# A change to a kernel

A Trainium2 kernel in raw Bass. Each change is traced through the code before it is run; then its result is given, and at the end why.

## The inputs

From the reference program:

~~~python
kernel_name = 'mk_gps_d1_gnn_r8_0906a6'
~~~

The reference program's inputs, by name, type and shape:

~~~text
x: float32 [12500, 256]
src: int32 [212500]
dst: int32 [212500]
L0_gnn_W1: float32 [256, 128]
L0_gnn_b1: float32 [128]
L0_gnn_W2: float32 [128, 256]
L0_gnn_b2: float32 [256]
L0_mix_W_qk: float32 [2, 256, 256]
L0_mix_b_qk: float32 [2, 256]
L0_mix_W_v: float32 [256, 256]
L0_mix_b_v: float32 [256]
L0_mix_gamma: float32 [256]
L0_mix_beta: float32 [256]
L0_ffn_attention_mask: float32 [8, 1, 1, 512]
L0_ffn_wr: float32 [256, 1]
L0_ffn_br: float32 [1]
L0_ffn_w1: float32 [256, 1024]
L0_ffn_b1: float32 [1024]
L0_ffn_w2: float32 [1024, 256]
L0_ffn_b2: float32 [256]
~~~

## The kernel

This version passes the check below. Parts that the changes do not touch are left out, as marked.

~~~python
import concourse.bass as bass
from concourse import mybir
from contextlib import ExitStack
import math
def gps_layer_kernel(nc, x, src, dst, W1, b1, W2, b2, W_qk, b_qk, W_v, b_v, gamma, beta, attention_mask, wr, br,
                     w1, fb1, w2, fb2, out):
    f32, bf16, i32, i16 = mybir.dt.float32, mybir.dt.bfloat16, mybir.dt.int32, mybir.dt.int16
    ALU, ACT, AX = mybir.AluOpType, mybir.ActivationFunctionType, mybir.AxisListType
    ds = bass.ds
    P = 128
    N, D = x.shape
    F = W1.shape[1]
    HID = w1.shape[1]
    E = src.shape[0]
    TILES = math.ceil(N / P)
    LAST = N - (TILES - 1) * P
    KD, KH = D // P, HID // P
    HALF = 8
    PAIR = 2 * HALF
    PAIRS = 4 * math.ceil(math.ceil(E / (PAIR * P)) / 4)
# ... lines 21 to 42 left out
    with ctx:
# ... lines 44 to 49 left out
        xs = sb("xs", [P, TILES, D])
# ... lines 51 to 57 left out
        rstd = sb("rstd", [P, TILES])
        nmr = sb("nmr", [P, TILES])
# ... lines 60 to 74 left out
        sm = sb("sm", [P, 64])
# ... lines 76 to 78 left out
        def carve(*dims, dt=f32, start=None):
            if start is not None:
                at[0] = start
            n = math.prod(dims)
            words = n if dt != bf16 else n // 2
            v = arena[:, at[0]:at[0] + words]
            at[0] += words
            assert at[0] <= ARENA, at[0]
            if dt != f32:
                v = v.bitcast(dt)
            names = " ".join("abcd"[:len(dims)])
            sizes = {"abcd"[i]: dims[i] for i in range(len(dims))}
            return v if len(dims) == 1 else v.rearrange(f"p ({names}) -> p {names}", **sizes)
        oh_r = carve(OH_BUFS, UNIT * PAIR, SUB, dt=bf16, start=0)
        oh_q = carve(OH_BUFS, UNIT * PAIR, SUBS * WIN, dt=bf16)
        wide_r = carve(2, HALF, SUB, dt=bf16, start=0)
        wide_q = carve(2, HALF, SUBS * TILES, dt=bf16)
        r_of = carve(CHUNKS)
        q_of = carve(CHUNKS)
        q_rel = carve(CHUNKS)
        xnA = carve(XN_BUFS, D)
        xTA = carve(2, D)
        zeros_b = carve(SUBS * (TILES + WIN), dt=bf16)
        cols_row = carve(PAIRS // UNIT)[0:1, :].bitcast(i32)
        ones_row = carve(P)[0:1, :]
        statsA = carve(GROUP, 6)
        mean2, ssq, dif = carve(GROUP), carve(GROUP), carve(GROUP)
        iota_n = carve(P)
        assert at[0] <= ARENA - PAIRS - SUBS * TILES
        ring = carve(2 * PAIR, F, start=0)
        S = carve(2, HALF, P)
        after_S = at[0]
        Wk = carve(KD, D)
# ... lines 112 to 118 stand in the diff
        Gs = carve(KD, D)
        GT = carve(KD, D)
        lam = carve(KD, D)
        bvrow = carve(D)
        bqb = carve(KD, P)
        fw1 = carve(KD, HID, start=after_S)
        fw2 = carve(KH, D)
        xnD = gW1[:, :, :].rearrange("p k f -> p (k f)")
        x1 = carve(D)
        ln = carve(D)
        base = carve(D)
        aggs = carve(F)
        H = carve(KH, P)
        T3 = H[:, KH - 3:KH, :]
        ones_m = carve(P, start=0)
        lower = carve(P)
        gt = carve(TILES)
        eq = carve(TILES)
        colsum = carve(TILES)
        BITS = 3
        CAND = (1 << BITS) - 1
        ROUNDS = [(b, min(BITS, 31 - b)) for b in range(0, 31, BITS)][::-1]
        part = carve(CAND)
        cand = carve(CAND)
        steps_of = carve(len(ROUNDS), CAND)
        reach = carve(CAND, TILES)
        ws = carve(TILES)
        before = carve(TILES)
        selw = carve(TILES)
        zer = carve(TILES)
        selection_end = at[0]
        accf = acc[:, 0:TILES, :].rearrange("p t f -> p (t f)")
        src_rows_i = accf[:, 0:ROW].bitcast(i32)
        src_rows = accf[:, ROW:2 * ROW]
        dst_rows_i = accf[:, 2 * ROW:3 * ROW].bitcast(i32)
        dst_rows = accf[:, 3 * ROW:4 * ROW]
        HG = GROUP // 2
        STEPS = TILES // HG
        acc_slots = TILES * F // (HG * D)
        arena_slots = (ARENA - selection_end) // (HG * D)
        SLOTS = acc_slots + arena_slots
        in_acc = accf.rearrange("p (s j d) -> p s j d", s=acc_slots, j=HG)
        in_arena = arena[:, ARENA - arena_slots * HG * D:ARENA].rearrange("p (s j d) -> p s j d", s=arena_slots, j=HG)
        slots = [in_acc[:, i] for i in range(acc_slots)] + [in_arena[:, i] for i in range(arena_slots)]
        rng = sm[:, 0:4]
        rrow = accf[0:1, 4 * ROW:4 * ROW + 26 * PAIRS].rearrange("p (r n) -> p r n", r=13)
        low_row = rrow[:, 5, PAIRS:2 * PAIRS]
        low_of = carve(PAIRS, start=ARENA - PAIRS)
        steps32 = carve(SUBS * TILES, start=ARENA - PAIRS - SUBS * TILES)
        stats = sb("stats", [P, 6])
        stats2 = sb("stats2", [P, 2, 6])
        mv = sb("mv", [P, 2])
        bank = [ctx.enter_context(nc.psum_tensor(f"bank{i}", [P, 512], f32)) for i in range(8)]
        visit_sum = [bank[0], bank[1]]
        pT, pK, pE, pG = bank[2], bank[3], bank[4], bank[5]
        pY1, pY = bank[3], bank[4]
        pH = [bank[5], bank[6]]
        pDeg = bank[7]
        ramp2 = bank[7][:, 0:2 * P]
        s_tail_zero = sem("x_tail_zeroed")
        s_xtail = sem("x_tail_loaded")
        s_x = [sem(f"x_group_loaded{g}") for g in range(GROUPS)]
        s_pad = sem("edge_padding_set")
        s_dst = sem("dst_rows_loaded")
        s_src = sem("src_rows_loaded")
        s_w1 = sem("W1_loaded")
        s_small = sem("small_inputs_loaded")
        s_const = sem("constants_made")
# ... lines 187 to 228 left out
        s_mxn = sem("mix_xn_ready")
# ... lines 230 to 233 left out
        s_mb = sem("mix_bias_ready")
        s_mE = sem("mix_exps_ready")
        s_mET = sem("mix_exps_transposed")
        s_mEe = sem("mix_exps_evacuated")
        s_mG = sem("mix_sums_ready")
        s_mu = sem("mix_sums_added")
        s_mch2 = sem("mix_sum_chain")
# ... lines 241 to 279 left out
        def control_words(engine_type, g, first, n):
            _, words = nc.values_load_multi_w_load_instructions(
                ctl[0:1, ds(g, 1), first:first + n].rearrange("p a c -> p (a c)"), engines=[engine_type], min_val=0,
# ... lines 283 to 292 left out
        def extra_steps(eng, engine_type, g, word):
            begin = nc.values_load(ctl[0:1, ds(g, 1), 3:4].rearrange("p a c -> p (a c)"), engines=[engine_type],
# ... lines 295 to 299 left out
        def _(sp):
# ... lines 301 to 309 left out
            def load_x(g):
                tiles = slice(g * GROUP, min((g + 1) * GROUP, TILES - 1))
                sp.dma_start(xs[:, tiles, :], x_tiles[:, tiles, :]).then_inc(s_x[g], 16)
# ... lines 313 to 318 left out
            sp.dma_start(xs[0:LAST, TILES - 1, :], x[(TILES - 1) * P:N, :]).then_inc(s_xtail, 16)
# ... lines 320 to 331 left out
            with sp.Fori(0, GROUPS) as g:
                sp.wait_ge(s_scaled, g + 1)
                sp.dma_start(table_t[0][:, ds(g * GROUP, GROUP), :], acc[:, ds(g * GROUP, GROUP), :]).then_inc(s_tab1, 16)
            with sp.Fori(0, TILES) as t:
                sp.wait_ge(s_fin, t + 1)
                sp.dma_start(table_t[1][:, ds(t, 1), :], acc[:, ds(t, 1), :]).then_inc(s_tab2, 16)
# ... lines 338 to 340 left out
            sp.sem_inc(s_basew, 16)
            with sp.Fori(0, TILES) as t:
                sp.wait_ge(s_base, t + 1)
                sp.dma_start(base_t[:, ds(t, 1), :], base.rearrange("p (a d) -> p a d", a=1)).then_inc(s_basew, 16)
# ... lines 345 to 352 left out
            for j in range(STEPS):
# ... lines 354 to 357 left out
                else:
                    sp.dma_start(out_t[:, j * HG:TILES - 1, :], slots[j % SLOTS][:, 0:HG - 1, :])\
                      .then_inc(s_to[j % SLOTS], 16)
                    sp.dma_start(out[(TILES - 1) * P:N, :], slots[j % SLOTS][0:LAST, HG - 1, :])\
# ... lines 362 to 368 left out
        def _(pool):
            pool.memset(dst_rows_i[0:PAIRS, EDGES_IN_LAST:ROW], PAD_NODE).then_inc(s_pad, 1)
            pool.memset(src_rows_i[0:PAIRS, EDGES_IN_LAST:ROW], 0).then_inc(s_pad, 1)
            pool.memset(xs[:, TILES - 1, :], 0.0).then_inc(s_tail_zero, 1)
# ... lines 373 to 387 left out
            def xn_of_group(g, first):
                pool.wait_ge(s_rstd, g + 1)
                for j in range(0, GROUP, 2):
                    n = g * GROUP + j
                    if not (first and j < XN_BUFS):
                        pool.wait_ge(s_TA, n - (1 if j < 2 else XN_BUFS - 1))
                    pool.tensor_tensor(xnA[:, j % XN_BUFS, :], xs[:, ds(n, 1), :].rearrange("p a d -> p (a d)"),
                                       bc(rstd[:, ds(n, 1)], [P, D]), ALU.mult).then_inc(s_xrA, 1)
                    pool.wait_ge(s_xrA, g * (GROUP // 2) + (j // 2 + 1))
                    pool.tensor_tensor(xnA[:, j % XN_BUFS, :], xnA[:, j % XN_BUFS, :], bc(nmr[:, ds(n, 1)], [P, D]),
                                       ALU.add).then_inc(s_xnA[0], 1)
            xn_of_group(0, True)
            with pool.Fori(1, GROUPS) as g:
                xn_of_group(g, False)
            sets = PAIRS // SETS
            def next_indices(gg):
                pool.tensor_copy(idx_now[:, gg % 2, :], src_idx[:, gg * SETS * PAIR:(gg + 1) * SETS * PAIR])\
                    .then_inc(s_idx, 1)
            def gather_layer(layer):
                for gg in range(sets):
                    pool.wait_ge(s_idx, layer * sets + gg + 1)
                    for i in range(SETS):
                        for h in range(2):
                            pool.wait_ge(s_sum[layer][h], gg * SETS + i + 1)
                            quarter = 2 * (i % 2) + h
                            for k in range(HALF):
                                c = i * PAIR + h * HALF + k
                                pool.indirect_dma_start(
                                    ring[:, quarter * HALF + k, :], None, table[layer],
                                    bass.IndirectOffsetOnAxis(ap=idx_now[:, gg % 2, c:c + 1], axis=0),
                                ).then_inc(s_gath[quarter][k // 2], 16)
                        if i == 1 and gg + 1 < sets:
                            next_indices(gg + 1)
# ... lines 421 to 428 left out
        def _(act):
# ... lines 430 to 437 left out
            def tile_a(g, j, first):
                n = g * GROUP + j
                if not (first and j < XN_BUFS):
                    act.wait_ge(s_TA, n - (1 if j < 2 else XN_BUFS - 1))
                act.activation(xnA[:, j % XN_BUFS, :], xs[:, ds(n, 1), :].rearrange("p a d -> p (a d)"), ACT.Identity,
                               bias=nmr[:, ds(n, 1)], scale=rstd[:, ds(n, 1)]).then_inc(s_xnA[1], 1)
            def tile_b(g, j, first):
                n = g * GROUP + j
                act.wait_ge(s_TA, n + 1)
                if not (first and j < 2):
                    act.wait_ge(s_hA, n - 1)
                act.activation(xTA[:, j % 2, :], bank[2 + j % 2][:, 0:D], ACT.Copy).then_inc(s_TAe, 1)
            def tile_c(g, j):
                n = g * GROUP + j
                act.wait_ge(s_hA, n + 1)
                act.activation(acc[:, ds(n, 1), :].rearrange("p a d -> p (a d)"), bank[4 + j % 2][:, 0:F],
                               ACT.Copy).then_inc(s_hAe, 1)
            def deviations(g):
                act.wait_ge(s_mvA, g + 1)
                act.activation(rstd[:, ds(g * GROUP, GROUP)], ssq, ACT.Sqrt, bias=epscol[:, 0:1],
                               scale=1.0 / D).then_inc(s_sdA, 1)
            def group(g, first, last):
                act.wait_ge(s_rstd, g + 1)
                for j in range(GROUP + 1):
                    if j < GROUP and j % 2 == 0:
                        tile_a(g, j + 1, first)
                    if j < GROUP:
                        tile_b(g, j, first)
                    if j >= 1:
                        tile_c(g, j - 1)
                    if j == GROUP // 3 and not last:
                        deviations(g + 1)
            deviations(0)
            group(0, True, False)
            with act.Fori(1, DEG_GROUPS) as g:
                group(g, False, False)
            act.wait_ge(s_deg, 1)
            for j in range(SUBS):
                last = act.activation(dinv[j * SUB:(j + 1) * SUB, :], pDeg[0:SUB, j:SUBS * TILES:SUBS], ACT.Sqrt, bias=1.0)
            last.then_inc(s_sq, 1)
            with act.Fori(DEG_GROUPS, GROUPS - 1) as g:
                group(g, False, False)
            group(GROUPS - 1, False, True)
            act.wait_ge(s_small, 16 * 11)
            act.wait_ge(s_tab1, 16 * GROUPS)
            act.dma_start(Wk, W_qk[1].rearrange("(k p) e -> p k e", p=P)).then_inc(s_mz, 16)
            act.dma_start(Wq, W_qk[0].rearrange("(k p) e -> p k e", p=P)).then_inc(s_mz, 16)
# ... lines 485 to 493 stand in the diff
                act.activation(sm[:, 22:24], sm[:, 20:22], ACT.Exp)
                for k in range(KD):
                    last = act.activation(ET[:, k, 0:n], pK[:, k * P:k * P + n], ACT.Exp, bias=sm[:, 24 + k:25 + k],
                                          accum_out=sm[:, 26 + k:27 + k])
                last.then_inc(s_mE, 1)
                act.wait_ge(s_mET, t + 1)
                act.activation(En.rearrange("p k n -> p (k n)"), pE[:, 0:D], ACT.Copy).then_inc(s_mEe, 1)
            with act.Fori(0, TILES - 1) as t:
                mix(t, P)
            mix(TILES - 1, LAST)
            for i, (dsts, srcs) in enumerate(((GT, pT), (WqT, pK))):
                act.wait_ge(s_m1, i + 1)
                act.activation(dsts.rearrange("p k d -> p (k d)"), srcs[:, :], ACT.Copy).then_inc(s_m2, 1)
            act.wait_ge(s_m3, 2)
            act.activation(sm[:, 34:36], sm[:, 32:34], ACT.Sqrt, bias=epscol[:, 0:1]).then_inc(s_m2, 1)
            act.wait_ge(s_m1, 4)
            act.activation(Pmix[:, :, :].rearrange("p k d -> p (k d)"), pG[:, :], ACT.Copy).then_inc(s_m2, 1)
            act.wait_ge(s_mixed, 1)
            with act.Fori(0, TILES) as t:
                act.activation(xnD, xs[:, ds(t, 1), :].rearrange("p a d -> p (a d)"), ACT.Identity,
                               bias=nmr[:, ds(t, 1)], scale=rstd[:, ds(t, 1)]).then_inc(s_dxn, 1)
                act.wait_ge(s_dT, t + 1)
                act.activation(T3.rearrange("p k n -> p (k n)"), pT[:, 0:3 * P], ACT.Copy).then_inc(s_dTe, 1)
                act.wait_ge(s_var, t + 1)
                act.activation(sm[:, 40:41], mv[:, 1:2], ACT.Sqrt, bias=epscol[:, 0:1]).then_inc(s_sd, 1)
                act.wait_ge(s_lT, t + 1)
                act.activation(T3[:, 0:KD, :].rearrange("p k n -> p (k n)"), pT[:, 0:D], ACT.Copy).then_inc(s_lTe, 1)
                for half in range(2):
                    act.wait_ge(s_h, t * 2 + (half + 1))
                    for k in range(half * (KH // 2), (half + 1) * (KH // 2)):
                        last = act.activation(H[:, k, :], pH[half][:, (k % 4) * P:(k % 4 + 1) * P],
                                              ACT.Gelu_apprx_tanh, bias=fb1col[:, k:k + 1])
                    last.then_inc(s_H, 1)
        @block.tensor
        def _(pe):
# ... lines 529 to 552 left out
            def transposes_a(g, j, first):
                n = g * GROUP + j
                pe.wait_ge(s_xnA[j % 2], g * (GROUP // 2) + (j // 2 + 1))
                if not (first and j < 2):
# ... lines 557 to 561 left out
            def h1_a(g, j, first):
                n = g * GROUP + j
                pe.wait_ge(s_TAe, n + 1)
                if not (first and j < 2):
# ... lines 566 to 570 left out
            def first_columns(g):
                _, words = nc.values_load_multi_w_load_instructions(
                    cols_row[0:1, ds(g * UNITS, UNITS)], engines=[mybir.EngineType.PE], min_val=0,
                    max_val=(1 << 31) - 1)
                cols = []
                for w in words:
                    w = pe.snap(w)
                    for col in (w & 0xFFFF, w >> 16):
                        cols.append(pe.snap(nc.s_assert_within(
                            pe.snap(col), 0, SUBS * (TILES - 1),
                            skip_runtime_bounds_check_because="the kernel's own table of columns holds no other")))
                return cols
            def degrees_of_unit(g, i, cols):
                pe.wait_ge(s_oh, g * UNITS + (i + 1))
                windows_of = [pDeg[0:SUB, ds(cols[i * UNIT + k], SUBS * WIN)] for k in range(UNIT)]
# ... lines 586 to 589 left out
            def group(g, first, windows):
                for j in range(GROUP + 1):
                    if j < GROUP:
                        transposes_a(g, j, first)
                    if windows and j == 0:
                        cols = first_columns(g)
                    if j >= 1:
                        h1_a(g, j - 1, first)
                    if windows and j > GROUP - UNITS:
                        degrees_of_unit(g, j - 1 - (GROUP - UNITS), cols)
            def degrees_in_full(gg, first, last_gg):
                for par in range(2):
                    pe.wait_ge(s_oh, gg * 2 + par + 1)
                    for c in range(HALF):
                        last = nc.tensor.matmul(pDeg[0:SUB, 0:SUBS * TILES], wide_r[:, par, c, :], wide_q[:, par, c, :],
                                                start=(first and par == 0 and c == 0),
                                                stop=(last_gg and par == 1 and c == HALF - 1))
# ... lines 607 to 609 left out
            with pe.If(span < WIN):
                nc.tensor.matmul(pDeg[0:SUB, 0:SUBS * (TILES + WIN)], zeros_b[:, 0:SUB], zeros_b, start=True, stop=False)
                group(0, True, True)
                with pe.Fori(1, DEG_GROUPS) as g:
# ... lines 614 to 616 left out
            with pe.Else():
                group(0, True, False)
                with pe.Fori(1, DEG_GROUPS) as g:
                    group(g, False, False)
                degrees_in_full(0, True, False)
                with pe.Fori(1, PAIRS - 1) as gg:
                    degrees_in_full(gg, False, False)
                degrees_in_full(PAIRS - 1, False, True)
                pe.wait_ge(s_ohu, 2 * PAIRS)
                pe.sem_inc(s_deg, 1)
            with pe.Fori(DEG_GROUPS, GROUPS) as g:
                group(g, False, False)
            def sum_half(h, quarter, gg1, before):
                for k in range(HALF):
                    if k in before:
                        before[k]()
                    if k % 2 == 0:
                        pe.wait_ge(s_gath[quarter][k // 2], gg1)
                    last = nc.tensor.matmul(visit_sum[h][:, 0:F], S[:, h, k, :], ring[:, quarter * HALF + k, :],
                                            start=(k == 0), stop=(k == HALF - 1))
                return last
            def visit(layer, gg1, g1, quarter, before):
                h = quarter % 2
                pe.wait_ge(s_S[layer][h], g1)
                sum_half(h, quarter, gg1, before).then_inc(s_sum[layer][h], 1)
            def extra_visits(layer, gg1, g, par, word):
                with pe.If(word > 0):
                    for h, (begin, windows) in enumerate(extra_steps(pe, mybir.EngineType.PE, g, word)):
                        with pe.Fori(0, windows) as i:
                            pe.wait_ge(s_xS[layer], begin + i + 1)
# ... lines 647 to 653 stand in the diff
                last.then_inc(s_mT, 1)
            def mix_keys(t, e):
                if e == 0:
                    pe.wait_ge(s_mTe, t + 1)
                for k in range(KD):
                    last = nc.tensor.matmul(pK[:, e * P:(e + 1) * P], Wk[:, k, e * P:(e + 1) * P], xT[:, k, :],
                                            start=(k == 0), stop=(k == KD - 1))
                if e == KD - 1:
                    last.then_inc(s_mK, 1)
            def mix_2(t):
                pe.wait_ge(s_mE, t + 1)
# ... lines 665 to 696 stand in the diff
                    last = nc.tensor.transpose(pT[:, k * D + c * P:k * D + (c + 1) * P], Gs[:, c, k * P:(k + 1) * P],
                                               ident[:, :])
            last.then_inc(s_m1, 1)
            for c in range(KD):
                for k in range(KD):
                    last = nc.tensor.transpose(pK[:, c * D + k * P:c * D + (k + 1) * P], Wq[:, k, c * P:(c + 1) * P],
                                               ident[:, :])
            last.then_inc(s_m1, 1)
            pe.wait_ge(s_m2, 1)
            for c in range(KD):
                for k in range(KD):
# ... lines 708 to 715 stand in the diff
                    last = nc.tensor.matmul(pG[:, k * D:(k + 1) * D], WqT[:, c, k * P:(k + 1) * P], lam[:, c, :],
                                            start=(c == 0), stop=(c == KD - 1))
            last.then_inc(s_m1, 1)
            for c in range(KD):
                last = nc.tensor.matmul(pT[:, 0:D], bqb[:, c, :], lam[:, c, :], start=(c == 0), stop=(c == KD - 1))
# ... lines 721 to 727 stand in the diff
                pe.wait_ge(s_dxn, t + 1)
                pe.wait_ge(s_aggs, t + 1)
                nc.tensor.transpose(pT[:, 0:P], aggs, ident[:, :])
                for k in range(KD):
                    last = nc.tensor.transpose(pT[:, (k + 1) * P:(k + 2) * P], xnD[:, k * P:(k + 1) * P], ident[:, :])
                last.then_inc(s_dT, 1)
            def ff_mixed(t):
                pe.wait_ge(s_dTe, t + 1)
                nc.tensor.matmul(pY1[:, 0:D], T3[:, 0, :], gW2[:, :], start=True, stop=False)
                for k in range(KD):
                    last = nc.tensor.matmul(pY1[:, 0:D], T3[:, k + 1, :], Pmix[:, k, :], start=False,
                                            stop=(k == KD - 1))
                last.then_inc(s_y1, 1)
            def ff_2(t):
                pe.wait_ge(s_ln, t + 1)
                for k in range(KD):
                    last = nc.tensor.transpose(pT[:, k * P:(k + 1) * P], ln[:, k * P:(k + 1) * P], ident[:, :])
                last.then_inc(s_lT, 1)
            def ff_hidden(t, half):
                if half == 0:
# ... lines 748 to 761 left out
            with pe.Fori(0, PAIRS // 2) as gg:
                for par in range(2):
                    g = gg * 2 + par
                    gg1 = pe.snap(gg * 32 + (32 + 32 * (PAIRS // 2)))
                    g1 = pe.snap(g + 1)
                    flags, extra = control_words(mybir.EngineType.PE, g, 1, 2)
                    (t0, f0), (t1, f1) = (stage(pe, flags, k) for k in range(2))
                    extra_visits(1, gg1, g, par, extra)
# ... lines 770 to 772 left out
                    visit(1, gg1, g1, 2 * par,
                          {1: lambda: of_tile(f1, ff_3, t1, 0), 4: lambda: of_tile(f1, ff_3, t1, 1),
                           6: lambda: of_tile(f0, ff_1, t0)})
                    visit(1, gg1, g1, 2 * par + 1,
# ... lines 777 to 784 left out
            with pe.Fori(tend, TILES) as t:
# ... lines 786 to 800 left out
        def _(dve):
# ... lines 802 to 815 left out
            def stats_of_group(g):
# ... lines 817 to 819 left out
                for j in range(GROUP):
                    last = dve.bn_stats(statsA[:, j, :],
                                        xs[:, ds(g * GROUP + j, 1), :].rearrange("p a d -> p (a d)"))
# ... lines 823 to 829 left out
                dve.scalar_tensor_tensor(dif, dif, float(D) / 4, dif, ALU.mult, ALU.mult)\
# ... lines 831 to 833 left out
            def scales_of_group(g):
                dve.wait_ge(s_sdA, g + 1)
                gs = ds(g * GROUP, GROUP)
                dve.reciprocal(rstd[:, gs], rstd[:, gs]).then_inc(s_rcpA, 1)
                dve.wait_ge(s_rcpA, g + 1)
                dve.scalar_tensor_tensor(nmr[:, gs], mean2, -0.5, rstd[:, gs],
                                         ALU.mult, ALU.mult).then_inc(s_rstd, 1)
# ... lines 841 to 865 left out
            link(dve.tensor_scalar(low_row, m_r, float(SUBS), None, ALU.mult))
            dve.sem_inc(s_zero, 1)
            low2 = low_row.rearrange("p (u k) -> p u k", k=UNIT)
            dve.scalar_tensor_tensor(cols_row, low2[:, :, 1], 65536.0, low2[:, :, 0], ALU.mult, ALU.add)
# ... lines 870 to 872 left out
            dve.sem_inc(s_win, 1)
# ... lines 874 to 888 left out
            def one_hots(kinds, cols, chunks):
                for to, of, width in kinds:
                    last = dve.tensor_tensor(
                        to, bc(steps32[:, 0:width].rearrange("p (a n) -> p a n", a=1), [P, chunks, width]),
                        bc(of[:, cols].rearrange("p (c a) -> p c a", a=1), [P, chunks, width]), ALU.is_equal)
                last.then_inc(s_oh, 1)
            def unit(g, i, first):
                if not (first and i < OH_BUFS):
                    dve.wait_ge(s_ohu, g * UNITS + (i if i == 0 else i - 3))
                one_hots(((oh_r[:, i % OH_BUFS], r_of, SUB), (oh_q[:, i % OH_BUFS], q_rel, SUBS * WIN)),
                         ds((g * UNITS + i) * (UNIT * PAIR), UNIT * PAIR), UNIT * PAIR)
            def in_full(gg, first):
                for par in range(2):
                    if not first:
                        dve.wait_ge(s_ohu, gg * 2 + par - 1)
                    one_hots(((wide_r[:, par], r_of, SUB), (wide_q[:, par], q_of, SUBS * TILES)),
                             ds(gg * PAIR + par * HALF, HALF), HALF)
            def group(g, first):
                for i in range(UNITS):
                    if i == (2 if first else 0):
                        stats_of_group(g + 1)
                    unit(g, i, first)
                    if i == UNITS - 3:
                        scales_of_group(g + 1)
            def control_table():
# ... lines 914 to 932 left out
                link(dve.scalar_tensor_tensor(tmp_r, flag_r, 128.0, rel_r, ALU.mult, ALU.add))
                link(dve.scalar_tensor_tensor(done_w, tmp_r[:, 0:PAIRS + 1], 256.0, tmp_r[:, 1:PAIRS + 2], ALU.mult,
# ... lines 935 to 947 left out
                link(dve.scalar_tensor_tensor(both_r, cnt2[:, :, 1], 256.0, cnt2[:, :, 0], ALU.mult, ALU.add))
                link(dve.tensor_tensor(both_r, both_r, some_r, ALU.mult))
                link(dve.tensor_copy(words(2, PAIRS), both_r))
                link(dve.tensor_tensor(steps_r, cnt2[:, :, 0], cnt2[:, :, 1], ALU.add))
                link(dve.scalar_tensor_tensor(steps_r, steps_r, 2.0, some_r, ALU.add, ALU.mult))
# ... lines 953 to 962 left out
            with dve.Else():
# ... lines 964 to 969 left out
                with dve.Fori(1, PAIRS) as gg:
                    in_full(gg, False)
            def scale(g):
                gs = slice(g * GROUP, (g + 1) * GROUP)
                dve.wait_ge(s_hAe, (g + 1) * GROUP)
                dve.tensor_tensor(acc[:, gs, :], acc[:, gs, :],
                                  bc(dinv[:, gs].rearrange("p (t a) -> p t a", a=1), [P, GROUP, F]),
                                  ALU.mult).then_inc(s_scaled, 1)
# ... lines 978 to 985 left out
            for g in range(DEG_GROUPS + 1, GROUPS):
                if g > DEG_GROUPS + 1:
                    stats_of_group(g)
                scale(scaled)
                scaled += 1
                scales_of_group(g)
            for g in range(scaled, GROUPS):
                scale(g)
# ... lines 994 to 996 left out
            link(dve.memset(Gs, 0.0))
            dve.wait_ge(s_small, 16 * 11)
            dve.wait_ge(s_tab1, 16 * GROUPS)
            for layer in range(2):
                for h in range(2):
                    dve.sem_inc(s_sum[layer][h], 2)
            def build(g, h, turn, base):
                return dve.scalar_tensor_tensor(
                    S[:, h], bc(dst_of[:, ds(g * PAIR + h * HALF, HALF)].rearrange("p (c a) -> p c a", a=1), [P, HALF, P]),
                    base, bc(ramp2[:, ds(turn, P)].rearrange("p (a n) -> p a n", a=1), [P, HALF, P]),
                    ALU.subtract, ALU.is_equal)
            def build_main(layer, g, h, turn):
                build(g, h, turn, base_col[:, ds(g * 2 + h, 1)]).then_inc(s_S[layer][h], 1)
            def add(h, t, turn):
                for k, mask in enumerate((from_base, below_base)):
                    a = acc[:, ds(t + k, 1), :].rearrange("p a f -> p (a f)")
                    last = dve.scalar_tensor_tensor(a, visit_sum[h][:, 0:F], mask[:, ds(turn, 1)], a, ALU.mult, ALU.add)
# ... lines 1014 to 1017 left out
            def extra_visits(layer, g, at_places, word):
                with dve.If(word > 0):
                    for h, (begin, windows) in enumerate(extra_steps(dve, mybir.EngineType.DVE, g, word)):
                        tile, turn = at_places[h]
                        base = sm[:, 61:62]
                        dve.tensor_copy(base, base_col[:, ds(g * 2 + h, 1)]).then_inc(s_xb[layer], 1)
                        dve.wait_ge(s_xb[layer], begin + 1)
                        dve.sem_inc(s_passed, 1)
                        with dve.Fori(0, windows) as i:
                            build(g, h, turn, base).then_inc(s_xS[layer], 1)
                            dve.wait_ge(s_xsum[layer], begin + i + 1)
                            here = nc.s_assert_within(
                                tile + i, 0, TILES - 1,
                                skip_runtime_bounds_check_because="a window begins at or below a node of the graph")
                            add(h, here, turn).then_inc(s_xfl[layer], 1)
                            dve.wait_ge(s_xfl[layer], begin + i + 1)
                            dve.tensor_scalar(base, base, float(P), None, ALU.add).then_inc(s_xb[layer], 1)
                            dve.wait_ge(s_xb[layer], begin + i + 2)
                            dve.sem_inc(s_passed, 1)
                        dve.memset(S[:, h], 0.0).then_inc(s_xS[layer], 1)
                        dve.sem_inc(s_xfl[layer], 1)
            def first_builds(layer):
                now, = control_words(mybir.EngineType.DVE, 0, 0, 1)
                for h, (_, turn) in enumerate(places(dve, now)):
                    build_main(layer, 0, h, turn)
            def finish_layer_1(t):
                a = acc[:, ds(t, 1), :].rearrange("p a f -> p (a f)")
                di = dinv[:, ds(t, 1)]
                dve.scalar_tensor_tensor(a, a, di, b1row[:, :], ALU.mult, ALU.add).then_inc(s_fin0, 1)
                dve.wait_ge(s_fin0, t + 1)
                dve.tensor_scalar(a, a, 0.0, di, ALU.max, ALU.mult).then_inc(s_fin, 1)
            def mix_1(t, n):
                k = [0]
                def step(ins):
                    k[0] += 1
# ... lines 1053 to 1058 stand in the diff
                step(dve.tensor_tensor(sm[:, 30:32], sm[:, 28:30], sm[:, 16:18], ALU.max))
                dve.tensor_tensor(sm[:, 20:22], sm[:, 16:18], sm[:, 30:32], ALU.subtract)
                step(dve.tensor_tensor(sm[:, 24:26], sm[:, 14:16], sm[:, 30:32], ALU.subtract))
                step(dve.tensor_copy(sm[:, 16:18], sm[:, 30:32]))
                dve.sem_inc(s_mb, 1)
            def mix_3(t):
                dve.wait_ge(s_mE, t + 1)
# ... lines 1066 to 1077 stand in the diff
                t0, f0 = stage(dve, flags, 0)
# ... lines 1079 to 1086 stand in the diff
                if n is not None:
                    mix_1(g, n)
                dve.wait_ge(s_fl[0][0], g1)
                add_main(0, 1, at_places[1], g3)
# ... lines 1091 to 1105 stand in the diff
                last = dve.tensor_scalar(Gs[:, c, :], Gs[:, c, :], sm[:, 18 + c:19 + c], None, ALU.mult)
            last.then_inc(s_m3, 1)
            dve.tensor_copy(bqb, bc(sm[:, 12:14].rearrange("p (k a) -> p k a", a=1), [P, KD, P]))
            dve.wait_ge(s_m1, 3)
            link(dve.tensor_tensor(lam, pE[:, :].rearrange("p (c d) -> p c d", c=KD),
                                   bc(bvrow.rearrange("p (a d) -> p a d", a=1), [P, KD, D]), ALU.add))
            for c in range(KD):
                link(dve.bn_stats(stats2[:, c, :], lam[:, c, :]))
                link(dve.bn_aggr(mv[:, :], stats2[:, c, :]))
# ... lines 1115 to 1122 stand in the diff
            link(dve.tensor_tensor(sm[:, 36:38], sm[:, 36:38], sm[:, 34:36], ALU.mult))
            link(dve.tensor_tensor(sm[:, 36:38], sm[:, 10:12], sm[:, 36:38], ALU.subtract))
            for c in range(KD):
# ... lines 1126 to 1139 stand in the diff
            first_builds(1)
            with dve.Fori(tend, TILES) as t:
                finish_layer_1(t)
            dve.wait_ge(s_tab2, 16 * TILES)
            class Chain:
                PER = 7
                def __init__(self, k=0):
                    self.k = k
                def step(self, t, ins):
                    self.k += 1
                    assert self.k <= Chain.PER
                    ins.then_inc(s_dch, 1)
                    dve.wait_ge(s_dch, t * Chain.PER + self.k)
            def ff_1(t, ch):
                ch.step(t, dve.tensor_scalar(aggs, acc[:, ds(t, 1), :].rearrange("p a f -> p (a f)"), dinv[:, ds(t, 1)],
                                             None, ALU.mult))
                dve.sem_inc(s_aggs, 1)
                ch.step(t, dve.tensor_tensor(x1, xs[:, ds(t, 1), :].rearrange("p a f -> p (a f)"), crow[:, :],
                                             ALU.add))
                dve.sem_inc(s_passed, 1)
            def ff_norm(t, ch):
# ... lines 1161 to 1163 left out
                dve.sem_inc(s_passed, 1)
# ... lines 1165 to 1167 left out
                dve.tensor_scalar(ln, x1, mv[:, 0:1], sm[:, 41:42], ALU.subtract, ALU.mult).then_inc(s_ln, 1)
            def ff_route(t, ch):
# ... lines 1170 to 1173 left out
                ch.step(t, dve.tensor_tensor_reduce(out=x1, in0=ln, in1=wrrow[:, :], scale=1.0, scalar=0.0,
                                                    op0=ALU.mult, op1=ALU.add, accum_out=sm[:, 42:43]))
                ch.step(t, dve.tensor_tensor(sm[:, 43:44], sm[:, 42:43], brcol[:, :], ALU.add))
                dve.tensor_copy(wts[:, ds(t, 1)], sm[:, 43:44])
                assert ch.k == Chain.PER
            def ff_3(t):
                rows = xs[:, ds(t, 1), :].rearrange("p a f -> p (a f)")
# ... lines 1181 to 1183 left out
                dve.tensor_scalar(rows, rows, sm[:, 43:44], None, ALU.mult).then_inc(s_wd, 1)
# ... lines 1185 to 1187 left out
            def pair_of_layer_2(g, last=False):
                g1, g3 = (g + 1, g + 3) if isinstance(g, int) else (dve.snap(g + 1), dve.snap(g + 3))
# ... lines 1190 to 1199 left out
                if not last:
                    build_main(1, g1, 0, turns[0])
# ... lines 1202 to 1205 left out
                dve.wait_ge(s_fl[1][0], g1)
                add_main(1, 1, at_places[1], g3)
                if not last:
                    dve.wait_ge(s_fl[1][1], g1)
                    build_main(1, g1, 1, turns[1])
            pair_of_layer_2(0)
            with dve.Fori(1, PAIRS - 1) as g:
# ... lines 1213 to 1219 left out
            def prepare_selection():
# ... lines 1221 to 1228 left out
                link(dve.tensor_scalar(sm[:, 57:58], lower[:, LAST:LAST + 1], 1.0, 3.0e38, ALU.subtract, ALU.mult))
            def leftover(t, before):
                ch = Chain()
                ff_1(t, ch)
                if before is not None:
                    ff_3(before)
                ff_norm(t, ch)
                ff_route(t, ch)
                if before is None:
                    prepare_selection()
            leftover(tend, None)
            with dve.If(tend + 1 < TILES):
                with dve.Fori(tend + 1, TILES) as t:
# ... lines 1242 to 1246 left out
            link(dve.tensor_tensor(wts[:, TILES - 1:TILES], wts[:, TILES - 1:TILES], lower[:, LAST:LAST + 1], ALU.mult))
            link(dve.tensor_tensor(wts[:, TILES - 1:TILES], wts[:, TILES - 1:TILES], sm[:, 57:58], ALU.add))
            link(dve.memset(key_i, 0))
            link(dve.tensor_scalar(eq, wts[:, :], 0.0, 0.0, ALU.is_ge, ALU.add, accum_out=part[:, 0:1]))
            dve.sem_inc(s_part, 1)
            dve.wait_ge(s_cnt, 1)
            link(dve.tensor_scalar(sm[:, 55:56], bank[2][:, 0:1], float(KSEL), None, ALU.is_ge))
            link(dve.tensor_scalar(sm[:, 58:59], sm[:, 55:56], 2.0, -1.0, ALU.mult, ALU.add))
            link(dve.tensor_scalar(sm[:, 56:57], sm[:, 55:56], float(KSEL - (N - KSEL + 1)), float(N - KSEL + 1),
                                   ALU.mult, ALU.add))
            link(dve.tensor_scalar(ws, wts[:, :], sm[:, 58:59], None, ALU.mult))
            link(dve.tensor_tensor(ws[:, TILES - 1:TILES], ws[:, TILES - 1:TILES], lower[:, LAST:LAST + 1], ALU.mult))
            link(dve.tensor_tensor(ws[:, TILES - 1:TILES], ws[:, TILES - 1:TILES], sm[:, 57:58], ALU.add))
            for i, (b, n) in enumerate(ROUNDS):
# ... lines 1261 to 1263 left out
                for c in range(m):
                    last = dve.tensor_scalar(reach[:, c, :], ws, cand[:, c:c + 1], 0.0, ALU.is_ge, ALU.add,
                                             accum_out=part[:, c:c + 1])
                last.then_inc(s_part, 1)
                dve.wait_ge(s_cnt, i + 2)
                link(dve.tensor_scalar(cand[:, 0:m], bank[2][:, 0:m], sm[:, 56:57], 0.0, ALU.is_ge, ALU.add,
                                       accum_out=rb))
                link(dve.tensor_scalar(add_i, rb, float(1 << b), None, ALU.mult))
                link(dve.tensor_tensor(key_i, key_i, add_i, ALU.bitwise_or))
            link(dve.tensor_scalar(key, key, sm[:, 58:59], None, ALU.mult))
            thr = key
            link(dve.tensor_scalar(gt, wts[:, :], thr, 0.0, ALU.is_gt, ALU.add, accum_out=sm[:, 51:52]))
            link(dve.memset(colsum, 0.0))
            link(dve.tensor_scalar(eq, wts[:, :], thr, None, ALU.is_equal))
            dve.sem_inc(s_part, 1)
            dve.wait_ge(s_cnt, 2 + len(ROUNDS))
            link(dve.tensor_copy(colsum, bank[2][:, 0:TILES]))
            link(dve.tensor_tensor_scan(before, colsum, zer, 0.0, ALU.add, ALU.add))
            link(dve.tensor_tensor(before, before, colsum, ALU.subtract))
            link(dve.tensor_tensor(before, before, bank[3][:, 0:TILES], ALU.add))
            link(dve.tensor_scalar(sm[:, 59:60], bank[4][:, 0:1], -1.0, float(KSEL), ALU.mult, ALU.add))
            link(dve.scalar_tensor_tensor(selw, before, sm[:, 59:60], eq, ALU.is_lt, ALU.mult))
            link(dve.tensor_tensor(selw, selw, gt, ALU.add))
            for i in range(STEPS):
                dve.wait_ge(s_tl[i % SLOTS], 16 * (i // SLOTS + 1))
                for j in range(HG):
                    t = i * HG + j
                    last = dve.scalar_tensor_tensor(slots[i % SLOTS][:, j, :], xs[:, t, :], selw[:, t:t + 1],
                                                    slots[i % SLOTS][:, j, :], ALU.mult, ALU.add)
# ... lines 1293 to 1315 left out
~~~

## The check

Each version is built for the chip and then run in the instruction-level simulator with its race detector on. The run must end, and the outputs must be finite and agree with the reference within bounds. A version can fail by a data race, a semaphore race, a deadlock, NaN or inf, wrong values, a read of memory that it has not written, or a refusal by the build. The simulator fills memory that was never written with NaN and refuses most reads of bytes that still belong to an earlier tile.

## Change 1, to the kernel above

~~~diff
--- before.py
+++ after.py
@@ -112,7 +112,7 @@
         Wv = carve(KD, D)
         Wq = carve(KD, D)
         WqT = carve(KD, D)
-        xn = carve(D)
+        xn2 = carve(2, D)
         xT = carve(KD, P)
         ET = carve(KD, P)
         En = carve(KD, P)
@@ -485,9 +485,6 @@
             act.dma_start(Wv, W_v.rearrange("(k p) e -> p k e", p=P)).then_inc(s_mz, 16)
             act.dma_start(bvrow, row(b_v)).then_inc(s_mz, 16)
             def mix(t, n):
-                act.wait_ge(s_mG, t + 1)
-                act.activation(xn, xs[:, ds(t, 1), :].rearrange("p a d -> p (a d)"), ACT.Identity,
-                               bias=nmr[:, ds(t, 1)], scale=rstd[:, ds(t, 1)]).then_inc(s_mxn, 1)
                 act.wait_ge(s_mT, t + 1)
                 act.activation(xT.rearrange("p k n -> p (k n)"), pT[:, 0:D], ACT.Copy).then_inc(s_mTe, 1)
                 act.wait_ge(s_mb, t + 1)
@@ -647,7 +644,7 @@
                             sum_half(h, 2 * par + h, gg1, {}).then_inc(s_xsum[layer], 1)
                         pe.wait_ge(s_xS[layer], begin + windows + 1)
                         pe.sem_inc(s_xsum[layer], 1)
-            def mix_1(t):
+            def mix_1(t, xn):
                 pe.wait_ge(s_mxn, t + 1)
                 for k in range(KD):
                     last = nc.tensor.transpose(pT[:, k * P:(k + 1) * P], xn[:, k * P:(k + 1) * P], ident[:, :])
@@ -665,32 +662,38 @@
                 for k in range(KD):
                     last = nc.tensor.transpose(pE[:, k * P:(k + 1) * P], ET[:, k, :], ident[:, :])
                 last.then_inc(s_mET, 1)
-            def mix_3(t):
+            def mix_3(t, xn, first):
                 pe.wait_ge(s_mEe, t + 1)
+                if not first:
+                    pe.wait_ge(s_mu, t)
                 for k in range(KD):
                     last = nc.tensor.matmul(pG[:, k * D:(k + 1) * D], En[:, k, :], xn, start=True, stop=True)
                 last.then_inc(s_mG, 1)
             pe.wait_ge(s_ctl, 1)
             pe.wait_ge(s_small, 16 * 11)
             pe.wait_ge(s_mz, 16 * 4)
-            pe.sem_inc(s_mG, 1)
-            def pair_of_layer_1(gg, par, mixing):
+            def pair_of_layer_1(gg, par, begins, ends, first=False):
                 g = gg * 2 + par
                 gg1 = pe.snap(gg * 32 + 32)
                 g1 = pe.snap(g + 1)
                 _, extra = control_words(mybir.EngineType.PE, g, 1, 2)
                 extra_visits(0, gg1, g, par, extra)
-                if mixing:
-                    visit(0, gg1, g1, 2 * par,
-                          {0: lambda: mix_1(g), 4: lambda: mix_keys(g, 0), 6: lambda: mix_keys(g, 1)})
-                    visit(0, gg1, g1, 2 * par + 1, {6: lambda: mix_2(g)})
-                    mix_3(g)
-                else:
-                    visit(0, gg1, g1, 2 * par, {})
-                    visit(0, gg1, g1, 2 * par + 1, {})
-            with pe.Fori(0, TILES // 2) as gg:
+                first_half, second_half = {}, {}
+                if ends:
+                    first_half[2] = lambda: mix_2(g - 1)
+                    second_half[6] = lambda: mix_3(g - 1, xn2[:, 1 - par, :], first)
+                if begins:
+                    first_half[4] = lambda: mix_1(g, xn2[:, par, :])
+                    second_half[0] = lambda: mix_keys(g, 0)
+                    second_half[2] = lambda: mix_keys(g, 1)
+                visit(0, gg1, g1, 2 * par, first_half)
+                visit(0, gg1, g1, 2 * par + 1, second_half)
+            pair_of_layer_1(0, 0, True, False)
+            pair_of_layer_1(0, 1, True, True, first=True)
+            with pe.Fori(1, TILES // 2) as gg:
                 for par in range(2):
-                    pair_of_layer_1(gg, par, True)
+                    pair_of_layer_1(gg, par, True, True)
+            pair_of_layer_1(TILES // 2, 0, False, True)
             pe.wait_ge(s_m3, 1)
             for c in range(KD):
                 for k in range(KD):
@@ -708,8 +711,7 @@
                     last = nc.tensor.matmul(pE[:, c * D:(c + 1) * D], GT[:, k, c * P:(c + 1) * P], Wv[:, k, :],
                                             start=(k == 0), stop=(k == KD - 1))
             last.then_inc(s_m1, 1)
-            for par in range(2):
-                pair_of_layer_1(TILES // 2, par, False)
+            pair_of_layer_1(TILES // 2, 1, False, False)
             pe.wait_ge(s_m3, 3)
             for k in range(KD):
                 for c in range(KD):
@@ -721,7 +723,7 @@
             last.then_inc(s_m1, 1)
             with pe.Fori(TILES // 2 + 1, PAIRS // 2) as gg:
                 for par in range(2):
-                    pair_of_layer_1(gg, par, False)
+                    pair_of_layer_1(gg, par, False, False)
             pe.wait_ge(s_mixed, 1)
             pe.wait_ge(s_fw, 32)
             def ff_1(t):
@@ -1053,6 +1055,8 @@
                     ins.then_inc(s_mch, 1)
                     dve.wait_ge(s_mch, t * 5 + k[0])
                 dve.wait_ge(s_mK, t + 1)
+                if n < P:
+                    dve.memset(ET[:, :, n:P], 0.0)
                 step(dve.tensor_reduce(sm[:, 28:30], pK[:, 0:D].rearrange("p (k n) -> p k n", k=KD)[:, :, 0:n], AX.X,
                                        ALU.max))
                 step(dve.tensor_tensor(sm[:, 28:30], sm[:, 28:30], sm[:, 14:16], ALU.add))
@@ -1066,12 +1070,15 @@
                 dve.tensor_tensor(sm[:, 18:20], sm[:, 18:20], sm[:, 22:24], ALU.mult).then_inc(s_mch2, 1)
                 dve.wait_ge(s_mch2, t + 1)
                 dve.tensor_tensor(sm[:, 18:20], sm[:, 18:20], sm[:, 26:28], ALU.add)
-                dve.wait_ge(s_mG, t + 2)
+                dve.wait_ge(s_mG, t + 1)
                 for k in range(KD):
                     last = dve.scalar_tensor_tensor(Gs[:, k, :], Gs[:, k, :], sm[:, 22 + k:23 + k],
                                                     pG[:, k * D:(k + 1) * D], ALU.mult, ALU.add)
                 last.then_inc(s_mu, 1)
-            def pair_of_layer_1(g, n, before, last=False):
+            def mix_xn(t, of):
+                dve.tensor_scalar(xn2[:, of, :], xs[:, ds(t, 1), :].rearrange("p a d -> p (a d)"), rstd[:, ds(t, 1)],
+                                  nmr[:, ds(t, 1)], ALU.mult, ALU.add).then_inc(s_mxn, 1)
+            def pair_of_layer_1(g, par, n=None, before=False, after=False, last=False):
                 g1, g3 = (g + 1, g + 3) if isinstance(g, int) else (dve.snap(g + 1), dve.snap(g + 3))
                 now, flags, extra = control_words(mybir.EngineType.DVE, g, 0, 3)
                 at_places, turns = places(dve, now), next_turns(dve, flags)
@@ -1079,8 +1086,6 @@
                 extra_visits(0, g, at_places, extra)
                 with dve.If(f0 > 0):
                     finish_layer_1(t0)
-                if before is not None:
-                    mix_3(before)
                 add_main(0, 0, at_places[0], g3)
                 if not last:
                     build_main(0, g1, 0, turns[0])
@@ -1091,15 +1096,18 @@
                 if not last:
                     dve.wait_ge(s_fl[0][1], g1)
                     build_main(0, g1, 1, turns[1])
+                if before:
+                    mix_3(g - 1)
+                if after:
+                    mix_xn(g + 1, 1 - par)
             first_builds(0)
-            pair_of_layer_1(0, P, None)
-            with dve.Fori(1, TILES - 1) as g:
-                pair_of_layer_1(g, P, g - 1)
-            mix_3(TILES - 2)
-            dve.memset(ET[:, :, LAST:P], 0.0)
-            with dve.Fori(TILES - 1, TILES) as g:
-                pair_of_layer_1(g, LAST, None)
-            mix_3(TILES - 1)
+            mix_xn(0, 0)
+            pair_of_layer_1(0, 0, n=P, after=True)
+            with dve.Fori(0, TILES // 2 - 1) as m:
+                for par in (1, 0):
+                    pair_of_layer_1(m * 2 + (2 - par), par, n=P, before=True, after=True)
+            pair_of_layer_1(TILES - 1, 1, n=LAST, before=True)
+            pair_of_layer_1(TILES, 0, before=True)
             dve.wait_ge(s_mu, TILES)
             link(dve.reciprocal(sm[:, 18:20], sm[:, 18:20]))
             for c in range(KD):
@@ -1115,8 +1123,7 @@
                 dve.tensor_copy(sm[:, 36 + c:37 + c], mv[:, 0:1])
                 link(dve.tensor_copy(sm[:, 32 + c:33 + c], mv[:, 1:2]))
             dve.sem_inc(s_m3, 1)
-            with dve.Fori(TILES, TILES + 1) as g:
-                pair_of_layer_1(g, None, None)
+            pair_of_layer_1(TILES + 1, 1)
             dve.wait_ge(s_m2, 3)
             link(dve.reciprocal(sm[:, 34:36], sm[:, 34:36]))
             link(dve.tensor_tensor(sm[:, 34:36], sm[:, 34:36], sm[:, 8:10], ALU.mult))
@@ -1126,14 +1133,12 @@
                 last = dve.tensor_scalar(lam[:, c, :], lam[:, c, :], sm[:, 34 + c:35 + c], sm[:, 36 + c:37 + c],
                                          ALU.mult, ALU.add)
             last.then_inc(s_m3, 1)
-            with dve.Fori(TILES + 1, TILES + 2) as g:
-                pair_of_layer_1(g, None, None)
             dve.wait_ge(s_m1, 5)
             dve.wait_ge(s_m2, 4)
             dve.tensor_tensor(crow[:, :], crow[:, :], pT[:, 0:D], ALU.add).then_inc(s_mixed, 1)
             with dve.Fori(TILES + 2, PAIRS - 1) as g:
-                pair_of_layer_1(g, None, None)
-            pair_of_layer_1(PAIRS - 1, None, None, last=True)
+                pair_of_layer_1(g, 0)
+            pair_of_layer_1(PAIRS - 1, 1, last=True)
             flags, = control_words(mybir.EngineType.DVE, PAIRS, 1, 1)
             tend, _ = stage(dve, flags, 0)
             dve.wait_ge(s_fl[0][1], PAIRS)
~~~

### Trace

1. The diff, hunk by hunk.
- `xn` (D words) becomes `xn2` (2×D) in the arena, and every later carve in that run moves.
- ACT `mix` loses its wait on `s_mG` and its write of `xn`.
- PE `mix_1` and `mix_3` take an `xn` argument. `mix_3` adds a wait on `s_mu` ≥ t, and the seed `sem_inc(s_mG, 1)` goes.
- PE `pair_of_layer_1` is pipelined: `mix_2(g-1)`, `mix_1(g)`, `mix_keys(g)`, `mix_3(g-1)` over pT, pK, pE, pG.
- The two PE call sites around `s_m3` change.
- DVE `mix_1` gains the memset of ET's tail.
- DVE `mix_3` waits `s_mG` ≥ t+1 instead of t+2.
- New DVE `mix_xn` signals `s_mxn`.
- DVE `pair_of_layer_1` drops the early `mix_3(before)` and gains a late `mix_3(g - 1)` and `mix_xn(g + 1, 1 - par)`.
- The DVE call sequence is rewritten.

2. `xn2` space and first bytes. Growth is D fp32 words per partition. ARENA's value is left out, so the total is not held against it here. The first write is `mix_xn(0, 0)`, after DVE's waits on `s_small` and on `s_tab1` ≥ 16·GROUPS. Stored tables imply scaled tiles, which imply `s_hAe`, hence finished phase-A matmuls over the old arena users. The operands are SBUF tensors with [P,1] scalars from `rstd` and `nmr`, legal for VectorE. The formula x·rstd+nmr equals the removed Identity activation.

3. `xn2` reuse. At pair g, can `mix_xn(g+1, 1-par)` overwrite slot 1-par while PE still reads it for tile g-1? DVE first runs `mix_3(g - 1)`, which waits `s_mG` ≥ g. PE raises that on its last matmul of `mix_3(g-1)`. For g=1, slot 0 is rewritten after `s_mG` ≥ 1. For g=0, slot 1 is fresh. The transposes of that slot are older on PE, whose matmuls complete in order. Closed by `dve.wait_ge(s_mG, t + 1)`.

4. pT, xT, pK. `mix_1(g)` rewrites pT after `mix_keys(g-1)` waited `s_mTe` ≥ g. ACT rewrites xT after `s_mT` ≥ g+1, later in PE order than the key matmuls of g-1. `mix_keys(g)` rewrites pK in the second half, after `mix_2(g-1)` in the first half waited `s_mE` ≥ g. That covers ACT's exps and, through `s_mb`, DVE's max. All ordered.

5. pE, En, pG. `mix_2(g)` comes after `mix_3(g-1)`, which waited `s_mEe` ≥ g, so pE is free. ACT writes En for g only after `s_mET` ≥ g+1, behind PE's matmuls on En for g-1. pG for tile t is rewritten after `s_mu` ≥ t, meaning DVE's `mix_3(t-1)` ended; tile 0 skips the wait. The removed `s_mG` seed matches the lowered threshold.

6. ET tail. `memset(ET[:, :, n:P])` follows `s_mK` ≥ TILES. PE's `mix_2(TILES-2)` precedes those key matmuls, so the old ET was read. ACT's next ET write needs `s_mb`, raised later on DVE. Ordered.

7. Progress. PE pair 0 issues `mix_keys(0)` within the second visit, so DVE `mix_1(0)` gets `s_mK`=1. PE pair 1 needs `s_mE` ≥ 1, `s_mxn` ≥ 2 (end of DVE pair 0) and `s_mEe` ≥ 1. PE pair 2 needs `s_mu` ≥ 1, from the end of DVE pair 1, itself fed by PE pair 1's `s_mG`. At the end, PE pair TILES runs `mix_3(TILES-1)` before waiting `s_m3`, and DVE does the same pair before raising it. No cycle is seen.

8. The small statistics in `sm`. Previously DVE ran `mix_3(g-1)` before `add_main(0, 0, ...)`, and `mix_1(g, n)` came after. Now the order within pair g is `mix_1(g, n)`, then `dve.wait_ge(s_fl[0][0], g1)`, `add_main(0, 1, ...)`, the build, then `mix_3(g - 1)`. `mix_3(t)` reads `sm[:, 22:24]` in `dve.tensor_tensor(sm[:, 18:20], sm[:, 18:20], sm[:, 22:24], ALU.mult)`, then `sm[:, 26:28]`, then `sm[:, 22 + k:23 + k]` as the Gs scale. Who writes these? ACT: `act.activation(sm[:, 22:24], sm[:, 20:22], ACT.Exp)`, and the exps with `accum_out=sm[:, 26 + k:27 + k]`. Each is a single copy, with no parity index.

9. Does anything hold ACT's tile g behind DVE's `mix_3(g-1)`? Take g=1. ACT has finished `mix(0)` once `s_mET` ≥ 1 arrives. In `mix(1)` it waits `s_mT` ≥ 2 (PE first half of pair 1) and `s_mb` ≥ 2. DVE raises `s_mb` to 2 at the end of `mix_1(1)`, before it reaches `mix_3(0)`. Directly after that wait ACT writes `sm[:, 22:24]`, then 26:28. No line stands between `act.wait_ge(s_mb, t + 1)` and that activation. The removed `act.wait_ge(s_mG, t + 1)` stood earlier in `mix` and has no replacement there.

10. Could the DVE side order it instead? `mix_3(0)` waits `s_mE` ≥ 1, already true from tile 0, and not ≥ 2. Its later `s_mG` ≥ 1 comes from PE's `mix_3(0)`, which depends on `s_mEe` ≥ 1, again tile 0. The internal `s_mch2` is DVE's own. So DVE's reads for tile 0 and ACT's writes for tile 1 touch the same bytes with no wait in either direction. The pattern repeats for each later g through TILES-1; at pair TILES no new `mix_1` runs. The Trainium architecture page states that engines run in parallel and that unsynchronised access to one memory is a hazard.

11. The effect on values follows too. ACT is likely to write first, since DVE still has window work between `mix_1` and `mix_3`. The running sums would then be rescaled by the next tile's factor and partial sums. A race detector meets the unordered pair at g=1, long before outputs are compared.

12. Forecast. The buffer, bank and progress checks close, while the single-copy `sm[:, 22:24]` and `sm[:, 26:28]` are unordered between ACT and DVE from pair 1 on every schedule. Wrong values would be the later symptom; arena overflow stays an unquantified lesser risk. A data race is expected first.

Verdict before the run: it fails with a data race (chance of passing: 5 in 100).

### Result

The version failed with a data race.

~~~text
RaceCondition: Single-core race (core 0)
READ(sm) without proper synchronization with prior op WRITE(sm) which is Activation instruction #276, but this READ is only synchronized with Activation instructions through #275.
Prior Instruction I-11734 : ACT Activation wait:S[mix_bias_ready]>=R[Activation_tmp_11729] out=[dt.float32@sm_set+22:[[64, 128], [1, 2]]] in=[dt.float32@sm_set+20:[[64, 128], [1, 2]], 0, 1, 0] func=ActivationFunctionType.Exp 
Current Instruction I-17213 : DVE TensorTensor wait:S[mix_exps_ready]>=R[DVE_tmp_16866] out=[dt.float32@sm_set+18:[[64, 128], [1, 2]]] in=[dt.float32@sm_set+18:[[64, 128], [1, 2]], dt.float32@sm_set+22:[[64, 128], [1, 2]]] op=AluOpType.mult  update:S[mix_sum_chain]++1
~~~

## Trying a fix

Step 9 of the trace found this fault: the message's prior write is ACT's `Exp` into `sm[:, 22:24]`, its current read DVE's `s_mch2` multiply. ACT must wait for `mix_3` of the previous tile; `s_mu` ≥ t supplies that and covers `sm[:, 26:28]` too.

~~~diff
--- before.py
+++ after.py
@@ -489,4 +489,5 @@
                 act.activation(xT.rearrange("p k n -> p (k n)"), pT[:, 0:D], ACT.Copy).then_inc(s_mTe, 1)
                 act.wait_ge(s_mb, t + 1)
+                act.wait_ge(s_mu, t)
                 act.activation(sm[:, 22:24], sm[:, 20:22], ACT.Exp)
                 for k in range(KD):
~~~

`s_mu` reaches t only on the last instruction of DVE's `mix_3(t - 1)`, behind its reads of both column pairs, so ACT's writes for tile t follow them. Tile 0 waits for zero. The new risk is a cycle, but `mix_3(t - 1)` needs only ACT's exps for t-1 and the `s_mTe` raised before this wait. PE asks for exps of t in pair t+1. A second hidden fault or the arena total remains possible. Chance of passing: 85 in 100.

The patched version passed the check.

The pass confirms that the race is gone and that the feared cycle does not arise; the patched version was not run on a chip. The wait cures the fault: the last instruction of `mix_3`, which comes after the reads of both column pairs, raises `s_mu`, and the wait stands after the `xT` copy. The try's list of what `mix_3(t - 1)` needs from ACT leaves out the `En` copy for t-1, which raises `s_mEe`; that copy stands in `mix(t - 1)`, before this wait, so it closes no cycle. It gives up the overlap of ACT's exps for tile t with DVE's work between `mix_1(t)` and the end of `mix_3(t - 1)`. `xn2` and the PE pipeline stay.

## Why change 1 failed

The deciding rule, from the code and the message, is that an overwrite of a single copy by another engine needs a wait that covers the old reader. In the first kernel `mix_3(before)` stood before `mix_1`, so DVE raised `s_mb` only after its reads. The Trainium skill's architecture page says that engines run in parallel and that unsynchronised access is a real hazard, so a chip could read the wrong factor too.

The trace in hindsight. The forecast was right, and steps 8 to 10 decided it. Step 9 lists the removed `act.wait_ge(s_mG, t + 1)`; PE raises that semaphore, so what had ordered DVE's reads was the place of `mix_3(before)`, which step 8 names. The message does not settle the `sm[:, 26:28]` pair, which the code left equally unordered and the added wait also covers. The message lists ACT's write as the prior operation, which agrees with step 11's order of arrival; its wrong values were not compared. Step 2 did not hold the space total against the left-out ARENA; the message is a race, so the build accepted `xn2`, which the patched version keeps.

To carry over. When a software pipeline moves a consumer behind the signal that lets the producer start the next tile, check every small single-copy statistic the consumer still reads, not only the large buffers that were doubled.
